# A change to a kernel

A Trainium2 kernel in raw Bass. Each change is traced through the code before it is run; then its result is given, and at the end why.

## The inputs

From the reference program:

~~~python
kernel_name = 'mk_xattn_ffn_d2_seqx_r4_fc6c06'
~~~

The reference program's inputs, by name, type and shape:

~~~text
x: float32 [128, 128, 256]
ctx_1024: float32 [128, 128, 256]
mask_1x1xSxS2_ik1: int32 [1, 1, 128, 128]
L0_xattn_w_q: float32 [256, 256]
L0_xattn_b_q: float32 [256]
L0_xattn_w_k: float32 [256, 256]
L0_xattn_b_k: float32 [256]
L0_xattn_w_v: float32 [256, 256]
L0_xattn_b_v: float32 [256]
L0_xattn_w_o: float32 [256, 256]
L0_xattn_b_o: float32 [256]
L0_ffn_Wg: float32 [256, 8]
L0_ffn_bg: float32 [8]
L0_ffn_W1: float32 [8, 256, 1024]
L0_ffn_b1: float32 [8, 1024]
L0_ffn_W2: float32 [8, 1024, 256]
L0_ffn_b2: float32 [8, 256]
L1_xattn_Wv: float32 [16, 16]
L1_xattn_Wk: float32 [16, 16]
L1_xattn_Wq: float32 [16, 16]
L1_xattn_Wo: float32 [256, 256]
L1_xattn_bo: float32 [256]
L1_ffn_W_fc: float32 [1024, 256]
L1_ffn_W_proj: float32 [256, 1024]
~~~

## The kernel

This version passes the check below. Parts that the changes do not touch are left out, as marked.

~~~python
from contextlib import ExitStack
import numpy as np
import concourse.bass as bass
from concourse import mybir
F32 = mybir.dt.float32
F16 = mybir.dt.float16
BF16 = mybir.dt.bfloat16
I32 = mybir.dt.int32
U32 = mybir.dt.uint32
ALU = mybir.AluOpType
ACT = mybir.ActivationFunctionType
AX = mybir.AxisListType
P = 128
S = 128
D = 256
KB = D // P
HEADS = 16
DK = D // HEADS
PAIR = 2
QB = HEADS // 2
EXP = 8
HID = 1024
HB = HID // P
EPS = 1e-5
LN_X, CTX_X, W_X, QK_X, Y_X, H_X = 10, 6, 8, 6, 6, 6
# ... lines 26 to 28 left out
PARTS = 3
CHUNKS = 4
CH = 4
# ... lines 32 to 34 left out
KEPT = 3e38
LOOP = 4
NOT_TURNED = 3
CUT_BY_MIN, CUT_BY_PRODUCT = (1,), (3,)
def p2(e):
    return float(2.0 ** e)
class Unit:
    def __init__(self, base, off):
        self.base, self.off = base, off
        self.slot, self.slot4 = off % 2, off % 4
        self.static = isinstance(base, int)
        self.no = base * LOOP + off
        self.turn = base * (LOOP // 2) + off // 2
# ... lines 48 to 52 left out
    def __init__(self, sem, per=1):
        self.sem, self.per = sem, per
    def wait(self, eng, unit, k=None):
        k = self.per if k is None else k
        v = unit.no * self.per + k
        if unit.static and v <= 0:
            return
        eng.wait_ge(self.sem, v)
class DmaSig:
    def __init__(self, sems, n=1):
        self.sems, self.n = sems, n
    def inc(self, dma, unit):
        dma.then_inc(self.sems[unit.slot], 16)
    def wait(self, eng, unit):
        if unit.static and unit.no < 0:
            return
        eng.wait_ge(self.sems[unit.slot], (unit.turn + 1) * (16 * self.n))
def settle(eng, ticks):
    eng.sem_inc(ticks, 1)
def run_steps(eng, tasks, count, depth, then=None, then_depth=0, start=0):
# ... lines 73 to 84 left out
    def __init__(self, users, count):
        self.users, self.count = users, count
        self.at = {u[0]: i for i, u in enumerate(users)}
# ... lines 88 to 97 left out
class Kit:
    def __init__(self, nc, ctx, stage, whole=None):
        self.nc, self.ctx, self.stage, self.whole, self.sems = nc, ctx, stage, whole or self, []
    def sb(self, name, shape, dt):
        return self.ctx.enter_context(self.nc.sbuf_tensor(f"{self.stage}_{name}", shape, dt))
    def ps(self, name, banks=1):
        return self.ctx.enter_context(self.nc.psum_tensor(f"{self.stage}_{name}", [P, 512 * banks], F32))
    def sem(self, name):
        self.whole.sems.append(self.nc.alloc_semaphore(name=f"{self.stage}_{name}"))
        return self.whole.sems[-1]
# ... lines 108 to 127 left out
    c = {"ident": k.sb("ident", [P, P], F32), "identb": k.sb("identb", [P, P], BF16),
         "ident16": k.sb("ident16", [P, P], F16)}
# ... lines 130 to 151 left out
        out[name] = tuple(k.sb(f"{name}_{x}", [P, n_in // P, n_out], F16) for x in ("hi", "lo"))
# ... lines 153 to 155 left out
def prepare_weights(kk, c, out, mats, rows, lifted=None):
    loads, turned, plain, biases, parts_of, raws = [], [], [], [], {}, {}
    bank = [kk.ps(f"prep_ps{i}") for i in range(2)]
    for name, w, tr in mats:
        r, n = w.shape
        hi, lo = out[name]
# ... lines 162 to 180 left out
    s_ld, s_t, s_hi, s_lo, s_row, s_clear, s_lift = (
        kk.sem(f"prep_{x}") for x in ("ld", "t", "hi", "lo", "row", "clear", "lift"))
    if lifted:
        column, kept, given, total = (kk.sb(f"lift_{x}", [P, KB], F32) for x in ("bq", "bk", "u", "sum"))
        s_col = kk.sem("prep_col")
    def jobs():
        for n, (blocks, hi, lo, x, _) in enumerate(turned):
            yield bank[n % 2][:, 0:len(blocks) * P], hi, lo, x, n + 1
        for src, hi, lo, x in plain + biases:
            yield src, hi, lo, x, 0
    count = len(turned) + len(plain) + len(biases)
    def sync(sp):
        for to, src in loads:
            sp.dma_start(to, src).then_inc(s_ld, 16)
        if lifted:
            for to, b in zip((column, kept), lifted[1:]):
                sp.dma_start(to[:, :].unsqueeze(2), b.rearrange("o (b p) -> p b o", p=P),
                             allow_slow_non_contiguous=True).then_inc(s_col, 16)
# ... lines 199 to 230 left out
        for n, (blocks, hi, lo, _, name) in enumerate(turned):
# ... lines 232 to 238 left out
    def scalar(act):
        act.wait_ge(s_ld, 16 * len(loads))
        for src, hi, lo, x, t in jobs():
            if t:
                act.wait_ge(s_t, t)
            act.activation(hi, src, ACT.Copy, scale=p2(x)).then_inc(s_hi, 1)
    def vector(v):
        if lifted:
            lift(v)
        v.wait_ge(s_ld, 16 * len(loads))
        for n, (src, hi, lo, x, t) in enumerate(jobs()):
            v.wait_ge(s_hi, n + 1)
            v.scalar_tensor_tensor(out=lo, in0=src, scalar=p2(x), in1=hi, op0=ALU.mult,
                                   op1=ALU.subtract).then_inc(s_lo, 1)
    return {"sync": sync, "tensor": tensor, "scalar": scalar, "vector": vector}, clear_rows, place_rows, (s_lo, count)
def output_bias(kk, w, io, ready):
    column, given = kk.sb("bv_column", [P, KB, 1], F32), kk.sb("bo_rows", [P, D], F32)
    wide = kk.sb("bv_wide", [P, KB, P], F32)
    hi, lo = kk.sb("bv_hi", [P, KB, P], F16), kk.sb("bv_lo", [P, KB, P], F16)
    bank = kk.ps("bv_ps")
    s_ld, s_v, s_pe = (kk.sem(f"bv_{x}") for x in ("ld", "v", "pe"))
    def sync(sp):
        sp.dma_start(column[:, :, :], io["L0_xattn_b_v"].rearrange("o (b p) -> p b o", p=P),
                     allow_slow_non_contiguous=True).then_inc(s_ld, 16)
        sp.dma_start(given[:, :], io["L0_xattn_b_o"].to_broadcast([P, D])).then_inc(s_ld, 16)
    def tensor(pe):
        s_lo, count = ready
        pe.wait_ge(s_lo, count)
        pe.wait_ge(s_v, 3)
        for kb in range(KB):
            m = three_passes(pe, bank[:, 0:D], hi[:, kb, :], lo[:, kb, :], w["wo"][0][:, kb, :], w["wo"][1][:, kb, :],
                             kb == 0, kb == KB - 1)
        m.then_inc(s_pe, 1)
# ... lines 272 to 280 left out
        v.scalar_tensor_tensor(out=w["bo_b"][:, :], in0=bank[:, 0:D], scalar=p2(-Y_X - W_X), in1=given[:, :],
                               op0=ALU.mult, op1=ALU.add)
    return {"sync": sync}, {"tensor": tensor, "vector": vector}
class Norm:
    def __init__(self, k, name, c, ticks_v, ticks_g, valid, products=2, xn=None):
        self.c, self.ticks_v, self.ticks_g, self.valid = c, ticks_v, ticks_g, valid
# ... lines 287 to 294 left out
        made = xn or [k.sb(f"{name}_xn{i}", [P, PAIR, D], F32) for i in range(products)]
# ... lines 296 to 366 left out
def v4(t):
    return t.rearrange("p (b n) -> p b n", b=KB)
def attention(nc, k0, c, w, io, n_seq, first, split_ahead=None, halves=None, then=None, lent=None):
    units = n_seq // PAIR
    NP = 4
    DEPTH = 12
# ... lines 373 to 376 left out
    with ExitStack() as ctx:
# ... lines 378 to 403 left out
        md = [nc.dram_tensor(f"max_scratch{int(first)}{i}", (PARTS * HEADS, PAIR * S), F16, kind="Internal").ap()
# ... lines 405 to 421 left out
        s_q, s_k, s_v, s_qh, s_ql, s_kh, s_kl, s_ve = (g(n) for n in "s_q s_k s_v s_qh s_ql s_kh s_kl s_vev".split())
# ... lines 423 to 435 left out
        read = {"y0": (s_yn, 1), "y1": (s_yn, 2), "t_y": (s_yl, 1), "o": (s_x1, 1), "t_max": (s_mte, 1),
                "t_x": (s_xl, 1), "q": (s_ql, 1), "k": (s_kl, 1), "v": (s_ve, 1),
                "t_c": (s_cl, 1)}
# ... lines 439 to 449 left out
        def follow(engine, eng):
            return not first and dict(then=more[engine](eng), then_depth=NEXT_DEPTH, start=NEXT_START[engine]) or {}
        def leaving(name, eng):
            task = more[name](eng)
            return DEPTH, lambda u: task(u.no - units + DEPTH)
# ... lines 455 to 459 left out
            def go(u):
                if with_min:
                    s_e.wait(eng, u, n + 1)
                else:
                    s_x[n].wait(eng, u)
                keep, op = (w["keep_min"], ALU.min) if with_min else (w["keep"], ALU.mult)
                p_n = pt[n][:, :, :]
                eng.tensor_tensor(p_n, p_n, keep[:, :].unsqueeze(1).to_broadcast([P, HB2, S]), op).then_inc(s_cut[n].sem, 1)
# ... lines 468 to 473 left out
        with nc.Block() as block:
            @block.sync
            def _(sp):
# ... lines 477 to 532 left out
                def stack_k(u):
                    if u.static and u.no < len(kS):
                        sp.wait_ge(s_fill, len(m3) + 2 * (u.no + 1))
                    if not first:
                        s_st.wait(sp, u.back(4))
                        for hh in range(2):
                            to = kS[u.slot4][64 * hh:64 * hh + 3 * DK, :, :]
# ... lines 540 to 550 left out
                def place_max(u):
                    d_m.wait(sp, u)
                    for hh in range(2):
                        src = md[u.slot].rearrange("(i h b) n -> h i b n", i=PARTS, h=2)[hh]
                        at = 64 * hh + 3 * DK
                        d_mp.inc(sp.dma_start(qS[u.slot4][at:at + PARTS, :, :], src), u)
                if first:
                    tasks = [(5, place_max), (3, stack_k), (2, store_q), (9, store_x1), (0, load_x), (4, store_ct),
                             (4, store_max), (9, store_h), (0, load_c), (2, store_k), (2, stack_q)]
# ... lines 560 to 566 stand in the diff
                    end = Unit(0, units - 2 + s)
                    d_x1.wait(sp, end)
                    d_h.wait(sp, end)
                    if first:
                        d_ct.wait(sp, end)
            @block.gpsimd
            def _(p):
# ... lines 574 to 584 left out
                def maxima(u):
# ... lines 586 to 603 left out
                def ctx_as_v(u):
# ... lines 605 to 607 left out
                    p.tensor_copy(vx[u.slot4][:, :, :, 0:DK],
                                  cin[u.slot][:, :, :].rearrange("p a (h d) -> p a h d", d=DK)).then_inc(s_ve.sem, 1)
                def norm0(u):
# ... lines 611 to 616 left out
                def bias_x(u):
# ... lines 618 to 620 left out
                    p.tensor_tensor(x, x, w["bo_b"][:, :].unsqueeze(1).to_broadcast([P, PAIR, D]),
                                    ALU.add).then_inc(s_xb.sem, 1)
                def rstd1(u):
                    ln1.rstd(p, u)
                    ln1.shift(p, u)
                def rows1(u):
                    d_h.wait(p, u.back(2))
                    ln1.split_rows(p, u, hr[u.slot], s_hrh, s_hr)
                def low_ahead(u):
# ... lines 630 to 636 stand in the diff
            @block.tensor
            def _(pe):
                ident = c["ident"][:, :]
                def free(name, u):
                    bank_of[name].wait(pe, name, u)
                def t_x(u):
                    ln0.s_xn.wait(pe, u)
                    free("t_x", u)
                    transpose_pair(pe, ring["t_x"], ln0.xn[u.slot], ident).then_inc(s_tx.sem, 1)
                def t_c(u):
                    d_c.wait(pe, u)
                    free("t_c", u)
                    transpose_pair(pe, ring["t_c"], cin[u.slot], ident).then_inc(s_tc.sem, 1)
# ... lines 650 to 711 left out
                    def go(u):
                        s_mx.wait(pe, u, n)
                        mask_tiles(score_bank, w["mask"], w["mask_x"])
# ... lines 715 to 738 left out
                    def go(u):
                        s_e.wait(pe, u, n)
                        mask_tiles(score_t_bank, w["maskT"], w["maskT_x"])
# ... lines 742 to 764 left out
                    def go(u):
                        s_ye.wait(pe, u, a + 1)
                        free(f"y{a}", u)
                        for ch in range(CHUNKS):
                            at = slice(ch * P, (ch + 1) * P)
                            m = pe.transpose(ring[f"y{a}"][:, at], yE[u.slot][:, a, at], ident)
                        m.then_inc(s_yt.sem, 1)
# ... lines 772 to 798 left out
                    def go(u):
                        after.wait(act, u)
                        for f, ago in freed:
                            f.wait(act, u.back(ago))
                        act.activation(slot_of(dst, u)[:, 0, :, :], v4(src), ACT.Copy, scale=scale,
                                       bias=bias).then_inc(done.sem, 1)
# ... lines 805 to 843 left out
                    def go(u):
                        s_e.wait(act, u, n + 1)
                        act.activation(pt[n][:, :, :], pt[n][:, :, :], ACT.Exp, scale=-1.0).then_inc(s_x[n].sem, 1)
                    return go
                def copy_y(a):
                    def go(u):
                        s_av.wait(act, u, 2 * (a + 1))
                        s_yt.wait(act, u.back(2), a + 1)
                        act.activation(yE[u.slot][:, a, :], av_bank[:, :], ACT.Copy).then_inc(s_ye.sem, 1)
# ... lines 853 to 876 left out
                    def go(u):
                        after.wait(v, u)
                        for f, ago in freed:
                            f.wait(v, u.back(ago))
                        v.scalar_tensor_tensor(out=slot_of(dst, u)[:, w0 + 1, :, :], in0=v4(src), scalar=scale,
                                               in1=slot_of(dst, u)[:, w0, :, :], op0=ALU.mult,
                                               op1=ALU.subtract).then_inc(done.sem, 1)
# ... lines 884 to 921 left out
                    def go(u):
                        s_s.wait(v, u, n + 1)
                        if n == 0:
                            s_m3.wait(v, u.back(2))
                        to = mx[u.slot][:, a, :].rearrange("p (h g j) -> p h g j", h=2, g=2)[:, :, g4, :]
                        v.tensor_reduce(to, score_bank[:, :].rearrange("p (h j n) -> p h j n", h=2, j=CH), AX.X,
                                        ALU.max).then_inc(s_mx.sem, 1)
# ... lines 929 to 949 left out
def gate_products(pe, bank, w, c, hT, sequences=PAIR):
    hi, lo = w["wg"]
    for a in range(sequences):
        out = bank[:, a * EXP:(a + 1) * EXP]
        at = slice(a * S, (a + 1) * S)
# ... lines 955 to 965 left out
    for name, to in (("L1_ffn_W_fc", "wfr"), ("L1_ffn_W_proj", "wpr")):
        rows, cols = io[name].shape
# ... lines 968 to 972 left out
LENT_BLOCKS = [("w1", 2), ("w1", 3), ("w1", 0), ("w1", 1), ("w1", 5), ("w1", 6), ("w1", 4), ("w2", 0), ("w2", 4), ("w2", 8),
# ... lines 974 to 980 left out
        rows = slice(j % 2 * HB // 2, (j % 2 + 1) * HB // 2)
# ... lines 982 to 984 left out
    def __init__(self, io, region, halves, sems):
        self.sources, self.halves = expert_sources(io), halves
        self.raw = [region[:, i * HID:(i + 1) * HID] for i in range(AHEAD)]
        self.staged = [region[:, (AHEAD + i) * HID:(AHEAD + i + 1) * HID].bitcast(F16) for i in range(AHEAD)]
        self.split = io["split"]
        self.s_ld, self.s_hi, self.s_scaled, self.s_lo, self.s_kept = sems
# ... lines 991 to 1000 left out
        both = t.rearrange("p (b t n) -> p b t n", b=HB // 2, t=2)
# ... lines 1002 to 1005 left out
    def load(self, sp, n):
        if n >= AHEAD:
            sp.wait_ge(self.s_lo, n - AHEAD + 1)
        sp.dma_start(self.view(n), self.sources[n]).then_inc(self.s_ld[n % AHEAD], 16)
    def high(self, act, n):
        act.wait_ge(self.s_ld[n % AHEAD], 16 * (n // AHEAD + 1))
        if n >= SPLIT_AHEAD + AHEAD:
            act.wait_ge(self.s_kept[n % AHEAD], 16 * ((n - SPLIT_AHEAD) // AHEAD))
        hi = self.parts(n)[0]
        act.activation(hi, self.raw_as(n, hi), ACT.Copy, scale=p2(W_X)).then_inc(self.s_hi, 1)
# ... lines 1016 to 1018 left out
        act.activation(raw, raw, ACT.Copy, scale=p2(W_X)).then_inc(self.s_scaled, 1)
    def low(self, g, n):
        g.wait_ge(self.s_scaled, n + 1)
        hi, lo = self.parts(n)
        g.tensor_tensor(lo, self.raw_as(n, hi), hi, ALU.subtract).then_inc(self.s_lo, 1)
# ... lines 1024 to 1031 left out
    arena = k.sb("experts", [P, 2 * EXP * HID + EXP * HB * 2 * D], F16)
# ... lines 1033 to 1038 left out
            "b1": k.sb("b1T", [P, EXP * HB], F32), "idx": k.sb("idx", [1, n_seq // PAIR + 1, 8], U32)}
# ... lines 1040 to 1056 left out
def passage(k, bank, before, c, w, late, io, idx_d, split_ahead, n_seq):
    units = n_seq // PAIR
# ... lines 1059 to 1110 left out
    def tensor(pe):
        def go(step):
            if step == 4:
                before["scores"].wait(pe, last)
                pe.wait_ge(s_h, 16)
                gate_products(pe, bank[0], late, c, h0, 1).then_inc(s_gp, 1)
                pe.wait_ge(s_b, 16)
                pe.transpose(bank[1][:, 0:EXP * HB], b1r, c["ident"][0:EXP * HB, 0:EXP * HB]).then_inc(s_t, 1)
        return go
    def vector(v):
        def go(step):
            if step == 4:
                v.wait_ge(s_gp, 1)
                v.tensor_scalar(logits, bank[0][:, 0:EXP], p2(-LN_X - W_X), None, ALU.mult).then_inc(s_gv, 1)
# ... lines 1125 to 1129 left out
                v.tensor_copy(w["b1"][:, :], bank[1][:, 0:EXP * HB])
# ... lines 1131 to 1137 left out
    return {"sync": sync, "tensor": tensor, "vector": vector, "sync_end": sync_end}
def read_experts(nc, eng, idx, row, cols):
    at = idx[0:1, bass.ds(row, 1), cols].rearrange("p o n -> p (o n)")
# ... lines 1141 to 1147 stand in the diff
        k = Kit(nc, ctx, f"{k0.stage}_loop", k0.whole)
        two = lambda name, shape, dt: [k.sb(f"{name}{i}", shape, dt) for i in range(2)]
        hT = two("moe_h", [P, 2, KB, PAIR * S], F16)
# ... lines 1151 to 1163 left out
        NB = 3
        hid_bank = [k.ps(f"hid{i}") for i in range(NB)]
        def hid(u, n):
# ... lines 1167 to 1172 stand in the diff
        s_g, s_gl, s_g8, s_gates = k.sig("m_g"), k.sig("m_gl"), k.sig("m_g8", PAIR), k.sig("m_gates", 5)
        d_h, d_x, d_o, d_xr = k.dsig("m_h"), k.dsig("m_x"), k.dsig("m_o"), k.dsig("m_xr")
        xt = two("moe_xt", [P, 2, KB, PAIR * S], F16)
        d_tr, d_ts = k.dsig("m_tr"), k.dsig("m_ts")
        turned = units - NOT_TURNED
        d_ks = k.dsig("m_ks", 6)
        ln = Norm(k, "ln0b", c, k.sem("ticks_v"), k.sem("ticks_g"), late["valid"], products=1)
# ... lines 1180 to 1183 left out
        w["b2"] = k.sb("b2", [P, EXP * D], F32)[:, :]
# ... lines 1185 to 1191 left out
        with nc.Block() as block:
            @block.sync
            def _(sp):
                def load(u):
                    s_m1.wait(sp, u.back(2))
                    d_h.inc(columns_in(sp, hT[u.slot][:, :, :, :], io["h"][u.no]), u)
                    if u.no == 0:
                        sp.dma_start(w["b2"], io["L0_ffn_b2"].rearrange("(o e) d -> o (e d)", o=1).to_broadcast([P, EXP * D])
                                     ).then_inc(s_b2, 16)
                    s_x2.wait(sp, u.back(2))
                    d_x.inc(sp.dma_start(x1[u.slot][:, :, :], x1v[u.no]), u)
# ... lines 1203 to 1212 left out
                def load_turned(u):
                    n, at = divmod(u.no - units // 2, 3)
                    if n in range(4) and not at:
# ... lines 1216 to 1218 left out
                        to, src = (late["wf"], io["wfr"]) if n < 2 else (late["wp"], io["wpr"])
                        sp.dma_start(to[n % 2], src[n % 2], transpose=True).then_inc(s_late, 16)
                def store_rows(u):
                    s_xr.wait(sp, u)
                    d_xr.inc(rows_out(sp, io["xn"][u.no], xr[u.slot][:, :, :, :]), u)
                def store(u):
                    s_xb.wait(sp, u)
                    d_o.inc(sp.dma_start(x2v[u.no], x2[u.slot][:, :, :]), u)
                def stack_k(u):
                    hi, lo = io["ct"][u.no][0], io["ct"][u.no][1]
                    for hh in range(2):
                        for i, part in enumerate((hi, lo, hi)):
                            src = part.rearrange("(b h d) n -> h d b n", h=2, d=DK)[hh]
                            d_ks.inc(sp.dma_start(io["ks"][u.no][hh, i * DK:(i + 1) * DK], src), u)
                def turn(u):
                    if u.no < turned:
                        d_xr.wait(sp, u)
                        d_ts.wait(sp, u.back(2))
                        d_tr.inc(columns_in(sp, xt[u.slot][:, :, :, :], io["xn"][u.no]), u)
                def store_turned(u):
                    if u.no < turned:
# ... lines 1240 to 1247 stand in the diff
                    d_ls.wait(sp, Unit(0, len(pieces) - 2 + s))
                    d_ks.wait(sp, Unit(0, units - 2 + s))
                    d_ts.wait(sp, Unit(0, turned - 2 + s))
            @block.gpsimd
            def _(g):
                def gates(u):
# ... lines 1254 to 1257 left out
                    g.tensor_tensor(gd[s][:, :], g8[s][:, :, 1], g8[s][:, :, 0], ALU.subtract).then_inc(s_gates.sem, 1)
# ... lines 1259 to 1261 left out
                    g.tensor_scalar(gs[s][:, :], ge[s][:, :], 1.0, p2(H_X + W_X), ALU.add, ALU.mult).then_inc(s_gates.sem, 1)
# ... lines 1263 to 1265 left out
                    g.tensor_tensor(gate[s][:, :, 1], gate[s][:, :, 0], ge[s][:, :], ALU.mult).then_inc(s_gates.sem, 1)
                def factors(u):
                    ln.rstd(g, u)
                    ln.shift(g, u)
                def rows(u):
                    d_xr.wait(g, u.back(2))
                    ln.split_rows(g, u, xr[u.slot], s_xrh, s_xr)
                def bias(u):
                    x = x2[u.slot][:, :, :]
                    g.tensor_tensor(x, x, late["bo_b"][:, :].unsqueeze(1).to_broadcast([P, PAIR, D]),
                                    ALU.add).then_inc(s_xb.sem, 1)
                def halves(u):
# ... lines 1278 to 1281 left out
                    g.tensor_scalar(lw[:, :], lw[:, :], p2(W_X), None, ALU.mult).then_inc(s_lx.sem, 1)
                    s_lx.wait(g, u)
# ... lines 1284 to 1290 stand in the diff
                def read(u):
                    values = read_experts(nc, pe, w["idx"], u.no, slice(0, 6))
# ... lines 1293 to 1316 left out
                def down(n, table):
                    a, ex, half = n // 4, n // 2 % 2, n % 2
                    def go(u):
# ... lines 1320 to 1324 left out
                        for j in range(4):
                            row = w["w2"][:, bass.ds(e, 1), 4 * half + j, :, :].rearrange("p o t n -> p (o t n)")
                            pe.matmul(o[:, :], hh[n % NH][:, j, :], row, start=half == 0 and j == 0, stop=False,
                                      skip_group_check=True)
                            m = pe.matmul(o[:, 0:D], hl[n % NH][:, j, :], row[:, 0:D], start=False,
                                          stop=half == 1 and j == 3, skip_group_check=True)
                        m.then_inc(s_m2.sem, 1)
                    return go
# ... lines 1333 to 1343 stand in the diff
                e_now = {}
                def read(u):
                    e_now.update(enumerate(read_experts(nc, act, w["idx"], u.no, slice(2, 6))))
                def gelu(n):
                    a, ex, half = n // 4, n // 2 % 2, n % 2
                    def go(u):
# ... lines 1350 to 1352 left out
                        for j in range(4):
                            i = act.activation(hf[n % NF][:, j, :], hid(u, n)[:, j * S:(j + 1) * S], ACT.Gelu,
                                               bias=w["b1"][:, bass.ds(e * HB + (4 * half + j), 1)],
                                               scale=p2(-LN_X - W_X))
                        i.then_inc(s_ge.sem, 1)
                    return go
# ... lines 1359 to 1365 stand in the diff
                def split(n):
                    def go(u):
                        s_ge.wait(v, u, n + 1)
                        s_m2.wait(v, u, n + 1 - NH)
                        v.tensor_scalar(hh[n % NH][:, :, :], hf[n % NF][:, :, :], p2(H_X), None, ALU.mult)\
# ... lines 1371 to 1377 left out
                def read(u):
                    if u.no == 0:
                        v.wait_ge(s_b2, 16)
                        v.tensor_scalar(w["b2"], w["b2"], p2(H_X + W_X), None, ALU.mult).then_inc(s_b2x, 1)
# ... lines 1382 to 1385 left out
                def top(u):
# ... lines 1387 to 1389 left out
                    v.tensor_scalar(gl[u.slot][:, :, :], gate_bank[:, 0:PAIR * EXP].rearrange("p (a n) -> p a n", a=PAIR),
                                    p2(-LN_X - W_X), None, ALU.mult).then_inc(s_gl.sem, 1)
# ... lines 1392 to 1403 left out
                            v.scalar_tensor_tensor(out=at, in0=w["b2"][:, bass.ds(e_now[2 * a + ex] * D, D)],
                                                   scalar=weight(u, a, ex), in1=at, op0=ALU.mult,
                                                   op1=ALU.add).then_inc(s_t.sem, 1)
                    return go
                def add(a):
                    def go(u):
# ... lines 1410 to 1413 left out
                        for i in range(4):
                            ex, part = i // 2, i % 2
                            to, done = (at, s_t) if i < 3 else (x2[u.slot][:, a, :], s_x2)
                            s_t.wait(v, u, 5 * a + i + 2)
                            v.scalar_tensor_tensor(out=to, in0=y_bank[a][ex][:, part * D:(part + 1) * D],
                                                   scalar=weight(u, a, ex), in1=at,
                                                   op0=ALU.mult, op1=ALU.add).then_inc(done.sem, 1)
# ... lines 1421 to 1425 left out
                for n in range(NC):
# ... lines 1427 to 1429 left out
                    if n == 5:
                        tasks.append((1, add_bias(0)))
                    if n == 3:
                        tasks.append((2, norm_stats))
                    if n == 2:
# ... lines 1435 to 1440 stand in the diff
            "wo": (k.sb("wo2_hi", [P, KB, D], F16), k.sb("wo2_lo", [P, KB, D], F16)),
# ... lines 1442 to 1521 stand in the diff
    y, one = np.float32(y), np.float32(FIRE)
    mem, n = np.float32(0), 0
# ... lines 1524 to 1531 left out
        lo, hi = 0, int(np.array(4.0 * FIRE, np.float32).view(np.uint32))
# ... lines 1533 to 1540 left out
def spiking(k, w, io, n_seq, hid_bank, y_bank, spare, before):
    units = n_seq // PAIR
    NC = HB // 2
# ... lines 1544 to 1573 left out
        def load(u):
            s_m1.wait(sp, u.back(2))
            if u.no >= units - 2:
                before["h"].wait(sp, u)
            d_h.inc(columns_in(sp, hT[u.slot][:, :, :, :], io["h3"][u.no]), u)
# ... lines 1579 to 1628 left out
        tasks = []
# ... lines 1630 to 1635 left out
            def go(u):
                s_m1.wait(act, u, n + 1)
                if u.no == 0:
                    before["products"].wait(act, ended)
                s_q.wait(act, u.back(1), n + 1)
                act.activation(r[n][:, :, :], v4(hid_bank[n]), ACT.Relu,
                               scale=p2(F_X // 2 - LN_X - W_X)).then_inc(s_r.sem, 1)
            return go
        def square(n):
            def go(u):
                s_r.wait(act, u, n + 1)
                s_m2.wait(act, u.back(1), n + 1)
                act.activation(fh[n][:, :, :], r[n][:, :, :], ACT.Square).then_inc(s_hi.sem, 1)
# ... lines 1649 to 1654 left out
        tasks = []
# ... lines 1656 to 1662 left out
            def go(u):
                s_r.wait(g, u, n + 1)
                if u.no == 0:
                    before["products"].wait(g, ended)
                wait_low(g, u.back(1), n)
                g.tensor_tensor(q[n][:, :, :], r[n][:, :, :], r[n][:, :, :], ALU.mult).then_inc(s_q.sem, 1)
            return go
        def low(n):
            return lambda u: low_part(g, u, n)
        tasks = []
# ... lines 1673 to 1695 left out
        def low(n):
            return lambda u: low_part(v, u, n)
        return [(1, low(0)), (1, low(1))] + [(2, count(n)) for n in range(STEPS)] + [(2, add_spikes)]
    return {"sync": sync, "sync_end": sync_end, "tensor": tensor, "scalar": scalar, "gpsimd": gpsimd, "vector": vector}
def build(nc, io, n_seq=128):
    with ExitStack() as ctx:
# ... lines 1702 to 1708 left out
        io["wfr"] = nc.dram_tensor("wfr_scratch", (2, HID, D), F16, kind="Internal").ap()
        io["wpr"] = nc.dram_tensor("wpr_scratch", (2, D, HID), F16, kind="Internal").ap()
# ... lines 1711 to 1713 left out
        region = k.sb("region", [P, 4 * HID], F32)
        halves = [k.sb(f"w1_first_{x}", [P, EXP, HID], F16) for x in ("hi", "lo")]
        io["split"] = nc.dram_tensor("split_scratch", (len(LENT_BLOCKS), P, 2 * HID), F16, kind="Internal").ap()
        w_late = late_views(region)
# ... lines 1718 to 1721 left out
        with ExitStack() as c12:
            w_experts = expert_buffers(Kit(nc, c12, "lent"), n_seq, halves)
            with ExitStack() as c1:
# ... lines 1725 to 1731 left out
                w["bo_b"] = k1.sb("bo_b", [P, D], F32)
                with ExitStack() as tmp:
                    kk = Kit(nc, tmp, "prep1", k1)
                    split, clear_rows, place_rows, ready = prepare_weights(
# ... lines 1736 to 1742 stand in the diff
                attention(nc, k1, c, w, io, n_seq, True, split_ahead=split_ahead, lent=lent_to_attention(w_experts),
                          then=lambda k, banks, others, pt, before: passage(k, banks[0:2], before, c, w_experts, w_late, io,
                                                                            idx_d, split_ahead, n_seq))
                k1.end_phase()
# ... lines 1747 to 1753 stand in the diff
            attention(nc, k3, c, w_late, io, n_seq, False, halves=halves, then=lambda k, *shared: spiking(k, w_late, io, n_seq, *shared))
_ROWS = ("L0_xattn_b_q", "L0_xattn_b_k", "L0_xattn_b_v", "L0_xattn_b_o", "L0_ffn_bg", "L1_xattn_bo")
def kernel(**inputs):
# ... lines 1757 to 1760 left out
    arrays, io = {}, {}
# ... lines 1762 to 1768 left out
        io[key] = nc.dram_tensor(f"in_{key}", a.shape, mybir.dt.from_np(a.dtype), kind="ExternalInput").ap()
    n_seq = io["x"].shape[0]
# ... lines 1771 to 1774 left out
~~~

## The check

Each version is built for the chip and then run in the instruction-level simulator with its race detector on. The run must end, and the outputs must be finite and agree with the reference within bounds. A version can fail by a data race, a semaphore race, a deadlock, NaN or inf, wrong values, a read of memory that it has not written, or a refusal by the build. The simulator fills memory that was never written with NaN and refuses most reads of bytes that still belong to an earlier tile.

## Change 1, to the kernel above

~~~diff
--- before.py
+++ after.py
@@ -560,7 +560,7 @@
                 else:
                     tasks = [(6, load_c), (5, store_max), (3, stack_q), (10, store_x1), (8, load_r), (5, place_max),
                              (2, store_q), (12, store_h), (0, load_xT), (2, stack_k)]
-                run_steps(sp, tasks + ([(0, ahead), (5, keep_ahead), leaving("sync", sp)] if first else []), units, DEPTH, **follow("sync", sp))
+                run_steps(sp, tasks + ([(2, ahead), (6, keep_ahead), leaving("sync", sp)] if first else []), units, DEPTH, **follow("sync", sp))
                 if more:
                     more["sync_end"](sp)
                 for s in range(2):
@@ -630,7 +630,7 @@
                     for n in split_ahead.due(u):
                         split_ahead.low(p, n)
                 if first:
-                    tasks = [(6, bias_x), (8, maxima), (5, norm0), (12, rstd1), (12, rows1), (7, low_ahead)]
+                    tasks = [(6, bias_x), (8, maxima), (8, low_ahead), (5, norm0), (12, rstd1), (12, rows1)]
                 else:
                     tasks = [(10, rstd1), (6, cut(p, 3)), (11, rows1), (5, ctx_as_v), (3, maxima)]
                 run_steps(p, tasks, units, DEPTH, **follow("gpsimd", p))
@@ -1141,7 +1141,7 @@
     _, values = nc.values_load_multi_w_load_instructions(at, engines=[eng.engine], min_val=0, max_val=EXP - 1,
                                                          skip_runtime_bounds_check_because="VectorE has clamped them")
     return values
-def experts(nc, k0, c, w, late, io, n_seq, spare):
+def experts(nc, k0, c, w, late, io, n_seq, spare, region):
     units = n_seq // PAIR
     NC = PAIR * 2 * 2
     with ExitStack() as ctx:
@@ -1167,6 +1167,7 @@
             return hid_bank[(u.no * NC + n) % NB]
         y_bank = [[k.ps(f"moe_y{a}{ex}") for ex in range(2)] for a in range(PAIR)]
         gate_bank = k.ps("moe_gate")
+        shared_heads = SharedHeads(k, c, late, io, region, gate_bank)
         gl, g8 = two("moe_gl", [P, PAIR, EXP], F32), two("moe_g8", [P, PAIR, EXP], F32)
         gate = two("moe_gate", [P, PAIR, 2], F32)
         gd, ge, gs = (two(f"moe_{x}", [P, PAIR], F32) for x in ("gd", "ge", "gs"))
@@ -1240,8 +1241,9 @@
                         d_tr.wait(sp, u)
                         d_ts.inc(sp.dma_start(io["xnt"][u.no], xt[u.slot][:, :, :, :]), u)
                 run_steps(sp, [(5, store_turned), (4, turn), (3, store_late), (2, load_late), (0, load), (1, stack_k),
-                               (3, store_rows), (3, store), (1, load_turned)], units, 3)
+                               (3, store_rows), (3, store), (1, load_turned), (1, shared_heads.sync(sp))], units, 3)
                 sp.wait_ge(s_late, 64)
+                sp.wait_ge(shared_heads.s_cross, 64)
                 for s in range(2):
                     d_o.wait(sp, Unit(0, units - 2 + s))
                     d_xr.wait(sp, Unit(0, units - 2 + s))
@@ -1284,7 +1286,7 @@
                     g.tensor_copy(lh[:, :], lw[:, :]).then_inc(s_lh.sem, 1)
                     s_lh.wait(g, u)
                     g.tensor_tensor(ll[:, :], lw[:, :], lh[:, :], ALU.subtract).then_inc(s_ll.sem, 1)
-                run_steps(g, [(1, gates), (2, factors), (2, rows), (2, bias), (2, halves)], units, 3)
+                run_steps(g, [(1, gates), (2, factors), (2, rows), (2, bias), (2, halves), (1, shared_heads.gpsimd(g))], units, 3)
             @block.tensor
             def _(pe):
                 e_now, e_before = {}, {}
@@ -1333,11 +1335,13 @@
                 def gate_logits(u):
                     d_h.wait(pe, u)
                     s_gl.wait(pe, u.back(1))
+                    shared_heads.bank_free(pe, u)
                     gate_products(pe, gate_bank, late, c, hT[u.slot]).then_inc(s_g.sem, 1)
                 tasks = [(1, read), (2, read_last), (1, gate_logits)]
                 for n in range(NC):
                     tasks.append((1, up(n)))
                     tasks.append((1, down(n - 3, e_now)) if n >= 3 else (2, down(n + NC - 3, e_before)))
+                tasks.insert(7, (1, shared_heads.tensor(pe, s_gl)))
                 run_steps(pe, tasks, units, 3)
             @block.scalar
             def _(act):
@@ -1359,7 +1363,7 @@
                 def norm(u):
                     s_xr.wait(act, u.back(1))
                     ln.apply_act(act, u, x2[u.slot])
-                run_steps(act, [(1, read)] + [(1, gelu(n)) for n in range(6)] + [(2, norm)]
+                run_steps(act, [(1, read)] + [(1, gelu(n)) for n in range(6)] + [(2, norm), (1, shared_heads.scalar(act))]
                           + [(1, gelu(n)) for n in range(6, NC)], units, 3)
             @block.vector
             def _(v):
@@ -1435,6 +1439,8 @@
                         tasks.append((2, add(1)))
                     if n == NC - 1:
                         tasks += [(1, add(0)), (1, add_bias(1))]
+                    if n == 6:
+                        tasks.append((1, shared_heads.vector(v)))
                 run_steps(v, tasks, units, 3)
 def shared_head_buffers(k):
     return {"wa": (k.sb("wa_hi", [P, 1, P], F16), k.sb("wa_lo", [P, 1, P], F16)),
@@ -1442,80 +1448,147 @@
             "mask": k.sb("mask4", [P, CH * S], BF16), "maskT": k.sb("maskT4", [P, CH * S], BF16),
             "keep": k.sb("keep", [P, S], F32), "keep_min": k.sb("keep_min", [P, S], F32), "mask_x": k.sb("mask4x", [P, CH * S], BF16), "maskT_x": k.sb("maskT4x", [P, CH * S], BF16), "valid": k.sb("valid", [P, PAIR], F32),
             "bo_b": k.sb("bo_b", [P, D], F32)}
-def prepare_shared_heads(kk, c, w, io):
-    masked = -1e20 * p2(2 * QK_X)
-    bd = [kk.sb(f"bd{i}", [P, P], F32) for i in range(3)]
-    wo = kk.sb("wo_raw2", [P, KB, D], F32)
-    woT = kk.sb("woT2", [P, KB, D], F32)
-    mi = kk.sb("mask_int", [P, S], I32)
-    kept, away = kk.sb("mask_kept", [P, S], F32), kk.sb("mask_away", [P, PAIR], F32)
-    b1, b2, b3, b4 = (kk.ps(f"sh_ps{i}") for i in range(4))
-    s_z, s_ld, s_mk, s_pe, s_v, s_a, s_row, s_turned, s_cross = (
-        kk.sem(f"sh_{x}") for x in ("z", "ld", "mk", "pe", "v", "a", "row", "turned", "cross"))
-    def gpsimd(g):
-        for t in bd:
-            g.memset(t[:, :], 0.0).then_inc(s_z, 1)
-        g.dma_start(mi[:, :], io["mask"].rearrange("a b s n -> (a b s) n")).then_inc(s_mk, 16)
-        g.dma_start(w["bo_b"][:, :], io["L1_xattn_bo"].to_broadcast([P, D])).then_inc(s_ld, 16)
-        g.dma_start(wo[:, :, :], io["L1_xattn_Wo"].rearrange("(b p) n -> p b n", p=P)).then_inc(s_ld, 16)
-        g.wait_ge(s_z, 3)
-        for t, name in zip(bd, ("Wq", "Wk", "Wv")):
-            for h in range(P // DK):
-                at = slice(h * DK, (h + 1) * DK)
-                g.dma_start(t[at, at], io[f"L1_xattn_{name}"]).then_inc(s_ld, 16)
-        def cross(to, given):
-            g.dma_start(to[0:64, :], given[64:128, :]).then_inc(s_cross, 16)
-            g.dma_start(to[64:128, :], given[0:64, :]).then_inc(s_cross, 16)
-        g.wait_ge(s_v, 1 + CH)
-        cross(w["mask_x"], w["mask"])
-        g.wait_ge(s_turned, CH)
-        cross(w["maskT_x"], w["maskT"])
-        g.wait_ge(s_cross, 64)
-    def tensor(pe):
-        pe.wait_ge(s_ld, 16 * (3 * (P // DK) + 2))
-        pe.matmul(b1[:, 0:P], bd[0][:, :], bd[1][:, :], start=True, stop=True).then_inc(s_pe, 1)
-        for ib in range(KB):
-            for ob in range(KB):
-                m = pe.transpose(b2[:, ib * D + ob * P:ib * D + (ob + 1) * P], wo[:, ob, ib * P:(ib + 1) * P],
-                                 c["ident"][:, :])
-        m.then_inc(s_pe, 1)
-        pe.wait_ge(s_v, 1)
-        for ib in range(KB):
-            m = pe.matmul(b3[:, ib * D:(ib + 1) * D], bd[2][:, :], woT[:, ib, :], start=True, stop=True)
-        m.then_inc(s_pe, 1)
-        pe.wait_ge(s_v, 1 + CH)
-        pe.transpose(b4[:, 0:S // 2].bitcast(BF16), w["mask"][:, 0:S], c["identb"][:, :]).then_inc(s_pe, 1)
-    def scalar(act):
-        act.wait_ge(s_pe, 1)
-        act.activation(w["wa"][0][:, 0, :], b1[:, 0:P], ACT.Copy, scale=p2(W_X)).then_inc(s_a, 1)
-        act.wait_ge(s_pe, 3)
-        act.activation(w["wo"][0][:, :, :], v4(b3[:, :]), ACT.Copy, scale=p2(W_X)).then_inc(s_a, 1)
+def prepare_valid(kk, w, io):
+    mi, kept = kk.sb("mask_int", [P, S], I32), kk.sb("mask_kept", [P, S], F32)
+    s_mask, s_kept = kk.sem("valid_mask"), kk.sem("valid_kept")
+    def sync(sp):
+        sp.dma_start(mi[:, :], io["mask"].rearrange("a b s n -> (a b s) n")).then_inc(s_mask, 16)
+        sp.dma_start(w["bo_b"][:, :], io["L1_xattn_bo"].to_broadcast([P, D])).then_inc(s_mask, 16)
     def vector(v):
-        v.wait_ge(s_pe, 2)
-        v.tensor_copy(woT[:, :, :], v4(b2[:, :])).then_inc(s_v, 1)
-        v.wait_ge(s_mk, 16)
-        v.tensor_scalar(kept[:, :], mi[:, :], 0.0, None, ALU.not_equal).then_inc(s_row, 1)
-        v.wait_ge(s_row, 1)
+        v.wait_ge(s_mask, 32)
+        v.tensor_scalar(kept[:, :], mi[:, :], 0.0, None, ALU.not_equal).then_inc(s_kept, 1)
+        v.wait_ge(s_kept, 1)
         for a in range(PAIR):
-            v.tensor_reduce(w["valid"][:, a:a + 1], kept[:, :], AX.X, ALU.max).then_inc(s_row, 1)
-        v.wait_ge(s_row, 1 + PAIR)
-        v.tensor_scalar(away[:, :], w["valid"][:, :], masked, None, ALU.mult).then_inc(s_row, 1)
-        v.wait_ge(s_row, 2 + PAIR)
+            v.tensor_reduce(w["valid"][:, a:a + 1], kept[:, :], AX.X, ALU.max)
+    return {"sync": sync, "vector": vector}
+class SharedHeads:
+    def __init__(self, k, c, w, io, region, bank):
+        self.c, self.w, self.io = c, w, io
+        self.bd = [region[:, i * P:(i + 1) * P] for i in range(3)]
+        self.wo = region[:, 3 * P:3 * P + KB * D].rearrange("p (b n) -> p b n", b=KB)
+        self.woT = region[:, 3 * P + KB * D:3 * P + 2 * KB * D].rearrange("p (b n) -> p b n", b=KB)
+        end = 3 * P + 2 * KB * D
+        self.mi, self.away = region[:, end:end + P].bitcast(I32), region[:, end + P:end + P + PAIR]
+        self.narrow, self.wide = bank[:, P:2 * P], bank[:, 2 * P:2 * P + D]
+        self.turned_mask = bank[:, P:P + S // 2].bitcast(BF16)
+        self.s_zero, self.s_ld, self.s_mask, self.s_product, self.s_turned, self.s_high = (
+            k.sem(f"sh_{x}") for x in "zero ld mask product turned high".split())
+        self.s_woT, self.s_masked, self.s_maskT, self.s_cross, self.s_low = (
+            k.sem(f"sh_{x}") for x in "woT masked maskT cross low".split())
+    def zero(self, g):
+        for t in self.bd:
+            g.memset(t, 0.0).then_inc(self.s_zero, 1)
+    def load(self, sp):
+        sp.dma_start(self.mi, self.io["mask"].rearrange("a b s n -> (a b s) n")).then_inc(self.s_mask, 16)
+        sp.dma_start(self.wo, self.io["L1_xattn_Wo"].rearrange("(b p) n -> p b n", p=P)).then_inc(self.s_ld, 16)
+    def load_heads(self, sp, i):
+        sp.wait_ge(self.s_zero, 3)
+        for h in range(P // DK):
+            at = slice(h * DK, (h + 1) * DK)
+            sp.dma_start(self.bd[i][at, at], self.io[f"L1_xattn_W{'qkv'[i]}"]).then_inc(self.s_ld, 16)
+    def multiply(self, pe):
+        pe.wait_ge(self.s_ld, 16 * (3 * (P // DK) + 1))
+        pe.matmul(self.narrow, self.bd[0], self.bd[1], start=True, stop=True).then_inc(self.s_product, 1)
+    def turn(self, pe, ib):
+        pe.wait_ge(self.s_ld, 16 * (3 * (P // DK) + 1))
+        if ib:
+            pe.wait_ge(self.s_woT, ib)
+        for ob in range(KB):
+            m = pe.transpose(self.wide[:, ob * P:(ob + 1) * P], self.wo[:, ob, ib * P:(ib + 1) * P], self.c["ident"][:, :])
+        m.then_inc(self.s_turned, 1)
+    def fold(self, pe, ib):
+        pe.wait_ge(self.s_woT, KB)
+        if ib:
+            pe.wait_ge(self.s_low, 1 + ib)
+        pe.matmul(self.wide, self.bd[2], self.woT[:, ib, :], start=True, stop=True).then_inc(self.s_product, 1)
+    def turn_mask(self, pe):
+        pe.wait_ge(self.s_masked, CH)
+        pe.wait_ge(self.s_low, 2 + KB)
+        pe.transpose(self.turned_mask, self.w["mask"][:, 0:S], self.c["identb"][:, :]).then_inc(self.s_turned, 1)
+    def high(self, act, n):
+        act.wait_ge(self.s_product, n + 1)
+        to, src = (self.w["wa"][0][:, 0, :], self.narrow) if n == 0 else (self.w["wo"][0][:, n - 1, :], self.wide)
+        act.activation(to, src, ACT.Copy, scale=p2(W_X)).then_inc(self.s_high, 1)
+    def low(self, v, n):
+        v.wait_ge(self.s_high, n + 1)
+        hi, lo, src = ((self.w["wa"][0][:, 0, :], self.w["wa"][1][:, 0, :], self.narrow) if n == 0 else
+                       (self.w["wo"][0][:, n - 1, :], self.w["wo"][1][:, n - 1, :], self.wide))
+        v.scalar_tensor_tensor(out=lo, in0=src, scalar=p2(W_X), in1=hi, op0=ALU.mult, op1=ALU.subtract).then_inc(self.s_low, 1)
+    def keep_turned(self, v, ib):
+        v.wait_ge(self.s_turned, ib + 1)
+        v.tensor_copy(self.woT[:, ib, :], self.wide).then_inc(self.s_woT, 1)
+    def masks(self, v):
+        masked = -1e20 * p2(2 * QK_X)
+        v.wait_ge(self.s_mask, 16)
+        v.tensor_scalar(self.away, self.w["valid"][:, :], masked, None, ALU.mult).then_inc(self.s_low, 1)
+        v.wait_ge(self.s_low, 1)
         for j in range(CH):
-            v.tensor_scalar(w["mask"][:, j * S:(j + 1) * S], mi[:, :], 0.0, away[:, 0:1], ALU.is_equal,
-                            ALU.mult).then_inc(s_v, 1)
-        v.wait_ge(s_a, 1)
-        v.scalar_tensor_tensor(out=w["wa"][1][:, 0, :], in0=b1[:, 0:P], scalar=p2(W_X), in1=w["wa"][0][:, 0, :],
-                               op0=ALU.mult, op1=ALU.subtract)
-        v.wait_ge(s_a, 2)
-        v.scalar_tensor_tensor(out=w["wo"][1][:, :, :], in0=v4(b3[:, :]), scalar=p2(W_X),
-                               in1=w["wo"][0][:, :, :], op0=ALU.mult, op1=ALU.subtract)
-        v.wait_ge(s_pe, 4)
+            v.tensor_scalar(self.w["mask"][:, j * S:(j + 1) * S], self.mi, 0.0, self.away[:, 0:1], ALU.is_equal,
+                            ALU.mult).then_inc(self.s_masked, 1)
+    def turned_masks(self, v):
+        v.wait_ge(self.s_turned, KB + 1)
         for j in range(CH):
-            v.tensor_copy(w["maskT"][:, j * S:(j + 1) * S], b4[:, 0:S // 2].bitcast(BF16)).then_inc(s_turned, 1)
-        v.tensor_scalar(w["keep"][:, :], b4[:, 0:S // 2].bitcast(BF16), 0.0, None, ALU.is_equal)
-        v.tensor_scalar(w["keep_min"][:, :], b4[:, 0:S // 2].bitcast(BF16), 0.0, KEPT, ALU.is_equal, ALU.mult)
-    return {"tensor": tensor, "scalar": scalar, "vector": vector, "gpsimd": gpsimd}
+            v.tensor_copy(self.w["maskT"][:, j * S:(j + 1) * S], self.turned_mask).then_inc(self.s_maskT, 1)
+        v.tensor_scalar(self.w["keep"][:, :], self.turned_mask, 0.0, None, ALU.is_equal).then_inc(self.s_maskT, 1)
+        v.tensor_scalar(self.w["keep_min"][:, :], self.turned_mask, 0.0, KEPT, ALU.is_equal, ALU.mult).then_inc(self.s_maskT, 1)
+    def cross(self, sp, to, given, made):
+        sp.wait_ge(made, CH)
+        for i in range(2):
+            sp.dma_start(to[64 * i:64 * i + 64, :], given[64 * (1 - i):64 * (1 - i) + 64, :]).then_inc(self.s_cross, 16)
+    def bank_free(self, pe, u):
+        for m, of in ((9, (self.s_low, 2)), (9, (self.s_woT, 1)), (12, (self.s_woT, 2)), (15, (self.s_low, 3)),
+                      (18, (self.s_low, 4)), (21, (self.s_maskT, CH + 2))):
+            if u.no == m:
+                pe.wait_ge(*of)
+    def sync(self, sp):
+        def go(u):
+            if u.no == 2:
+                self.load(sp)
+            elif u.no in (3, 4, 5):
+                self.load_heads(sp, u.no - 3)
+            elif u.no == 14:
+                self.cross(sp, self.w["mask_x"], self.w["mask"], self.s_masked)
+            elif u.no == 25:
+                self.cross(sp, self.w["maskT_x"], self.w["maskT"], self.s_maskT)
+        return go
+    def tensor(self, pe, logits_read):
+        def go(u):
+            if u.no in (8, 11, 14, 17, 20):
+                logits_read.wait(pe, u)
+            if u.no == 8:
+                self.multiply(pe)
+                self.turn(pe, 0)
+            elif u.no == 11:
+                self.turn(pe, 1)
+            elif u.no in (14, 17):
+                self.fold(pe, (u.no - 14) // 3)
+            elif u.no == 20:
+                self.turn_mask(pe)
+        return go
+    def scalar(self, act):
+        def go(u):
+            if u.no in (8, 14, 17):
+                self.high(act, (8, 14, 17).index(u.no))
+        return go
+    def vector(self, v):
+        def go(u):
+            if u.no == 7:
+                self.masks(v)
+            elif u.no == 8:
+                self.low(v, 0)
+                self.keep_turned(v, 0)
+            elif u.no in (14, 17):
+                self.low(v, (u.no - 14) // 3 + 1)
+            elif u.no == 11:
+                self.keep_turned(v, 1)
+            elif u.no == 20:
+                self.turned_masks(v)
+        return go
+    def gpsimd(self, g):
+        def go(u):
+            if u.no == 1:
+                self.zero(g)
+        return go
 F_X = 4
 STEPS, BETA, FIRE = 5, 0.9, 1.0
 def spikes_of(y):
@@ -1736,7 +1809,7 @@
                         kk, c, w, mats, gate_bias, ("wq", io["L0_xattn_b_q"], io["L0_xattn_b_k"]))
                     load_bias, fold_bias = output_bias(kk, w, io, ready)
                     together(nc, {"gpsimd": clear_rows}, make_constants, load_bias, split, fold_bias, {"sync": place_rows},
-                             prepare_shared_heads(kk, c, w_late, io))
+                             prepare_valid(kk, w_late, io))
                 split_ahead = SplitAhead(io, region, halves, (
                     [k1.sem(f"raw_there{i}") for i in range(AHEAD)], k1.sem("raw_high"), k1.sem("raw_scaled"),
                     k1.sem("raw_low"), [k1.sem(f"raw_kept{i}") for i in range(AHEAD)]))
@@ -1747,7 +1820,7 @@
             with ExitStack() as c2:
                 k2 = Kit(nc, c2, "phase2")
                 spare = k2.sb("spare", [P, 5 * HID], F32)
-                experts(nc, k2, c, w_experts, w_late, io, n_seq, spare)
+                experts(nc, k2, c, w_experts, w_late, io, n_seq, spare, region)
                 k2.end_phase()
         with ExitStack() as c3:
             k3 = Kit(nc, c3, "phase3")
~~~

### Trace

1. The diff, in order:
   - `sp` in attention 1: `ahead` delay 0 to 2, `keep_ahead` 5 to 6. GpSimd: `low_ahead` delay 7 to 8, moved before `norm0`.
   - `experts` takes `region` and builds `SharedHeads` on `gate_bank`. SP, GpSimd, PE, ACT and DVE each get a delay-1 task. `gate_logits` gets `bank_free`. SP ends with a wait on `s_cross` for 64.
   - `prepare_shared_heads` is removed with its four banks. `prepare_valid` keeps the mask load, `bo_b` and `valid`.
   - `SharedHeads` has 11 semaphores, scratch in `region`, PSUM columns 128:512 of the gate bank, and steps at units 1 to 25.

2. Split-ahead delays. Can `load(n)` deadlock on `s_lo`? `region` holds 4*HID columns as AHEAD raw plus AHEAD staged blocks, so AHEAD is 2 and `load(n)` waits for the low of n-2. The distance from load to low was 7 steps and is now 6, so SP waits for a relatively earlier GpSimd step. Keep to low stays at 2 steps. The ACT task's delay and `due` are left out. Low moves later, so its wait on `s_scaled` loosens. Load moves 2 later and keep 1 later against ACT; the printed lines show no cycle, but this stays partly unproved.

3. Scratch bytes. `bd` takes columns 0:384, `wo` 384:896, `woT` 896:1408, `mi` 1408:1536, `away` 1536:1538, and `region` has 4096. There is no internal overlap. The staged stores of phase 1 read `region`; can they still be in flight at unit 1? The split blocks have to be back in the expert arena before any expert is used at unit 0, and `k1.end_phase()` stands between. The lines with the final waits are left out.

4. Loads. GpSimd zeroes three tiles at unit 1 and raises `s_zero` to 3; `load_heads` waits for 3. The transfers on `s_ld` are 1 for `wo` and 3*8 heads, 25*16 = 400. PE waits for 16*(24+1) = 400, the full total, so no partial count can pass for data landed (the Trainium skill's DMA page warns of exactly that). `s_mask` has one transfer and a wait for 16. SP issues the last heads at unit 5, PE needs them at unit 8.

5. PE, unit 8. The new task sits at index 7, after `read, read_last, gate_logits, up0, down, up1, down`. `logits_read.wait(pe, u)` holds it until DVE has read the logits of unit 8. Could DVE's `top(8)` need a later PE task? `top` reads only the gate bank, written at index 2. Its place in the vector list is left out; `add_bias(0)` at n = 5 already needs its gates.

6. Bank conflict inside unit 8. `multiply` writes columns 128:256 and raises `s_product` to 1; `turn(pe, 0)` follows at once and writes columns 256:512 of the same bank. ACT's `high(0)` waits only for `s_product >= 1` and reads 128:256. The PSUM page of the Trainium skill says such a pair collides even on different columns. Does anything order them? ACT's shared task stands after `gelu(0)` to `gelu(5)` of unit 8. `gelu(5)` consumes `up(5)` of unit 8, which PE issues after index 7. The TensorE page says matmuls complete in program order, and ACT is strict FIFO. So `high(0)` starts after `turn(0)` has finished. DVE's `low(0)` waits for `s_high >= 1`, and `keep_turned(0)` for `s_turned >= 1`. Ordered.

7. Next PE write, `gate_logits` of unit 9. `bank_free` waits for `s_low >= 2` and `s_woT >= 1`. `s_low` values: `away` 1, `low(0)` 2, `low(1)` 3, `low(2)` 4. So both DVE reads are done, and ACT's read before them. Does this wait close a cycle? DVE's task follows `split(6)` of unit 8, which needs `gelu(6)` and 7-NH downs. In the step of unit 8 PE issues `down(n-3)` for n = 3..7, five downs, all eight ups too. NH of at least 2 suffices, and `hh[n % NH]` is a ring. `gelu(6)` stands behind `high(0)`, which needs only `s_product`. No cycle.

8. Later units.
   - 11: `turn(1)` needs `s_woT >= 1`, already met at 9; `bank_free` at 12 waits for 2.
   - 14: `fold(0)` needs `s_woT >= 2` and raises `s_product` to 2; ACT `high(1)` waits 2, DVE `low(1)` makes `s_low` 3; `bank_free` at 15 waits 3.
   - 17: `fold(1)` waits `s_low >= 2`; 3 was met at 15. `s_product` 3, `s_low` 4, and `bank_free` at 18 waits 4.
   - 20: `turn_mask` waits `s_masked >= 4` and `s_low >= 4`; `s_turned` becomes 3, DVE waits KB+1 = 3. Six increments follow, and `bank_free` at 21 waits CH+2 = 6.
   Each PE write also waits for the unit's logits to be read, so the bank has one user at a time.

9. Accumulation bits. A `start=True` clears the whole bank's bits per the PSUM page. `gate_products` closes its groups inside its own task, and every shared matmul is a single start/stop. The cleared bits of 128:256 do no harm, since data stays and nothing accumulates there. Nothing is lost.

10. DVE's mask part at unit 7. `away` is written, `s_low >= 1` is waited for before it serves as pointer scalar, `valid` comes from phase 1. `prepare_valid` waits for both transfers (32) and for `s_kept` before reducing. The last reduces carry no increment; the block end stands before their readers. Output `turned_mask` is 64 fp32 columns as 128 BF16, matching a BF16 transpose. All operands of GpSimd are in SBUF.

11. Crossing. SP at unit 14 waits `s_masked >= 4` (made at 7), at unit 25 `s_maskT >= 4` (made at 20). Four transfers make 64, and SP waits for 64 before phase 3.

12. `load_turned` overwrites `region` from unit units//2 = 32, given 128 sequences. Are PE's reads of `bd`, `wo` and `woT` ordered before that? SP's wait at 25 follows DVE `turned_masks`, after PE `turn_mask`, after `s_low` 4, after `fold(1)`. The `mi` reads precede on DVE. The chain closes. The late `wa`, `wo`, masks are shown used only in the second attention.

13. Weighing. No printed line yields a fault. The riskiest new access is `turn(0)` writing the bank whose other columns ACT's `high(0)` reads; ACT's place behind `gelu(5)` closes it. Residual doubt is in the left-out `top` position, the ACT delay of the split, and the phase 1 drain of `region`. The forecast is a pass.

Verdict before the run: it passes the check (chance of passing: 82 in 100).

### Result

The version passed the check.

## Why change 1 passed

A near version failed with a data race:

~~~text
PsumBankConflict: PSUM bank conflict (core 0): Activation READ(phase2_loop_moe_gate) and the earlier PE WRITE(phase2_loop_moe_gate) both use PSUM bank 7, partitions 0-31, and nothing orders them: the earlier instruction is PE instruction #13347 and engine Activation is only synchronized with PE instructions through #13325.
Prior Instruction I-41427 :  PE Matmult out=[dt.float32@phase2_loop_moe_gate_set+8:[[512, 128], [1, 8]]] in=[dt.float16@all_bg_rows_set:[[8, 128], [1, 8]], dt.float16@all_ones10_set:[[256, 128], [1, 128]]] start_tensor_calc=False stop_tensor_calc=True tile_size=(128, 128) tile_position=(0, 0)  update:S[phase2_loop_m_g]++1
[cut]
~~~

From that version to this one (the hunks that bear on the fault; 2 others are left out):

~~~diff
--- before.py
+++ after.py
@@ -1336,4 +1336,5 @@
                     d_h.wait(pe, u)
                     s_gl.wait(pe, u.back(1))
+                    shared_heads.bank_free(pe, u)
                     gate_products(pe, gate_bank, late, c, hT[u.slot]).then_inc(s_g.sem, 1)
                 tasks = [(1, read), (2, read_last), (1, gate_logits)]
@@ -1341,5 +1342,5 @@
                     tasks.append((1, up(n)))
                     tasks.append((1, down(n - 3, e_now)) if n >= 3 else (2, down(n + NC - 3, e_before)))
-                tasks.append((1, shared_heads.tensor(pe)))
+                tasks.insert(7, (1, shared_heads.tensor(pe, s_gl)))
                 run_steps(pe, tasks, units, 3)
             @block.scalar
@@ -1363,6 +1364,6 @@
                     s_xr.wait(act, u.back(1))
                     ln.apply_act(act, u, x2[u.slot])
-                run_steps(act, [(1, read)] + [(1, gelu(n)) for n in range(6)] + [(2, norm)]
-                          + [(1, gelu(n)) for n in range(6, NC)] + [(1, shared_heads.scalar(act))], units, 3)
+                run_steps(act, [(1, read)] + [(1, gelu(n)) for n in range(6)] + [(2, norm), (1, shared_heads.scalar(act))]
+                          + [(1, gelu(n)) for n in range(6, NC)], units, 3)
             @block.vector
             def _(v):
@@ -1438,5 +1439,7 @@
                         tasks.append((2, add(1)))
                     if n == NC - 1:
-                        tasks += [(1, add(0)), (1, add_bias(1)), (1, shared_heads.vector(v))]
+                        tasks += [(1, add(0)), (1, add_bias(1))]
+                    if n == 6:
+                        tasks.append((1, shared_heads.vector(v)))
                 run_steps(v, tasks, units, 3)
 def shared_head_buffers(k):
@@ -1527,10 +1530,15 @@
         for j in range(CH):
             v.tensor_copy(self.w["maskT"][:, j * S:(j + 1) * S], self.turned_mask).then_inc(self.s_maskT, 1)
-        v.tensor_scalar(self.w["keep"][:, :], self.turned_mask, 0.0, None, ALU.is_equal)
-        v.tensor_scalar(self.w["keep_min"][:, :], self.turned_mask, 0.0, KEPT, ALU.is_equal, ALU.mult)
+        v.tensor_scalar(self.w["keep"][:, :], self.turned_mask, 0.0, None, ALU.is_equal).then_inc(self.s_maskT, 1)
+        v.tensor_scalar(self.w["keep_min"][:, :], self.turned_mask, 0.0, KEPT, ALU.is_equal, ALU.mult).then_inc(self.s_maskT, 1)
     def cross(self, sp, to, given, made):
         sp.wait_ge(made, CH)
         for i in range(2):
             sp.dma_start(to[64 * i:64 * i + 64, :], given[64 * (1 - i):64 * (1 - i) + 64, :]).then_inc(self.s_cross, 16)
+    def bank_free(self, pe, u):
+        for m, of in ((9, (self.s_low, 2)), (9, (self.s_woT, 1)), (12, (self.s_woT, 2)), (15, (self.s_low, 3)),
+                      (18, (self.s_low, 4)), (21, (self.s_maskT, CH + 2))):
+            if u.no == m:
+                pe.wait_ge(*of)
     def sync(self, sp):
         def go(u):
@@ -1544,6 +1552,8 @@
                 self.cross(sp, self.w["maskT_x"], self.w["maskT"], self.s_maskT)
         return go
-    def tensor(self, pe):
+    def tensor(self, pe, logits_read):
         def go(u):
+            if u.no in (8, 11, 14, 17, 20):
+                logits_read.wait(pe, u)
             if u.no == 8:
                 self.multiply(pe)
@@ -1558,6 +1568,6 @@
     def scalar(self, act):
         def go(u):
-            if u.no in (9, 15, 18):
-                self.high(act, (9, 15, 18).index(u.no))
+            if u.no in (8, 14, 17):
+                self.high(act, (8, 14, 17).index(u.no))
         return go
     def vector(self, v):
@@ -1565,11 +1575,12 @@
             if u.no == 7:
                 self.masks(v)
-            elif u.no == 9:
+            elif u.no == 8:
+                self.low(v, 0)
                 self.keep_turned(v, 0)
-            elif u.no in (10, 16, 19):
-                self.low(v, (10, 16, 19).index(u.no))
-            elif u.no == 12:
+            elif u.no in (14, 17):
+                self.low(v, (u.no - 14) // 3 + 1)
+            elif u.no == 11:
                 self.keep_turned(v, 1)
-            elif u.no == 22:
+            elif u.no == 20:
                 self.turned_masks(v)
         return go
~~~

The easiest break is the gate bank, now shared by `gate_products` and the shared-head work. At unit 8 PE writes columns 128:512. ACT's `high(0)` and DVE's `low(0)` and `keep_turned(0)` then read them, and PE's next write there is the gate product of unit 9. `shared_heads.bank_free(pe, u)` stands before it and waits for `s_low` 2 and `s_woT` 1. `low(0)` raises `s_low` to 2 only after `wait_ge(self.s_high, n + 1)`, so ACT's read is also finished. The later pairs (12, 15, 18, 21) do the same.

The near version had no `bank_free` and ran `high` at units 9, 15 and 18, as ACT's last task. Its message names an Activation READ of `phase2_loop_moe_gate` and an earlier PE write that updates `phase2_loop_m_g`, which is `gate_products`. ACT was synchronized only through PE #13325, the write is #13347. Likely this is the following unit's gate product: the same unit's stands before `up(7)`, which ACT's `gelu(7)` has consumed. The unit is not printed.

The deciding rule is the message's: two engines on one bank and partitions need an order. The Trainium skill's PSUM page agrees, even for disjoint columns.

On a chip. No chip run of this version is shown, and a pass in the simulator leaves that open.

The trace in hindsight. The forecast was right. Step 7 decided it: `bank_free` at unit 9 puts the next `gate_products` behind both DVE reads and, through `s_high`, behind ACT's read. This is the ordering the near version lacked. Step 8 carries it correctly to `s_low` 3 and 4 and `s_maskT` 6. Step 6 rightly closes the separate pair `turn(0)` and `high(0)`.

The recounts hold: 25*16 = 400 on `s_ld`, 1538 region columns, 11 semaphores, 64 on `s_cross`.

Steps 2, 3, 5, 6 and 7 lean on left-out lines: ACT's split-ahead delay, the drain of `region`, the place of `top`, the wait in `gelu`, and NH. The pass settles these doubts for the simulator only.

To carry over. When side work borrows columns of a PSUM bank that a loop rewrites, check that the writer's next trip waits for every engine's last read of that bank, directly or through a chain such as `s_high` to `s_low`, and that this wait closes no cycle with the reader's place in its task list.
